# A change to a kernel

A Trainium2 kernel in Tile. Each change is traced through the code before it is run; then its result is given, and at the end why.

## The inputs

From the reference program:

~~~python
kernel_name = 'mk_seq_preln_d1_jaxref_r8_549cf1'
_drawn_inputs = setup_inputs
def setup_inputs(seed: int=0):
    np.random.seed(seed)
    _w = jnp.asarray
    def _L0_attn_setup():
        import jax, jax.numpy as jnp
        import numpy as np
        EPS = 1e-05
        HEADS = 16
        DIM_HEAD = 64
        SCALE = DIM_HEAD ** (-0.5)
        def _layernorm(x, g, b):
            mu = jnp.mean(x, axis=-1, keepdims=True)
            var = jnp.var(x, axis=-1, keepdims=True)
            return (x - mu) * jax.lax.rsqrt(var + EPS) * g + b
        key = jax.random.key(seed)
        ks = jax.random.split(key, 4)
        b, n, dim = (2, 256, 128)
        inner = HEADS * DIM_HEAD
        x = jax.random.normal(ks[0], (b, n, dim), dtype=jnp.float32)
        Wq = jax.random.normal(ks[1], (dim, inner), dtype=jnp.float32) * dim ** (-0.5)
        Wkv = jax.random.normal(ks[2], (dim, 2 * DIM_HEAD), dtype=jnp.float32) * dim ** (-0.5)
        Wo = jax.random.normal(ks[3], (inner, dim), dtype=jnp.float32) * inner ** (-0.5)
        return {'x': x, 'ln1_g': jnp.ones((dim,), jnp.float32), 'ln1_b': jnp.zeros((dim,), jnp.float32), 'Wq': Wq, 'Wkv': Wkv, 'Wo': Wo, 'ln2_g': jnp.ones((dim,), jnp.float32), 'ln2_b': jnp.zeros((dim,), jnp.float32)}
    _L0_attn_in = _L0_attn_setup()
    def _L0_ffn_setup():
        import jax, jax.numpy as jnp
        import numpy as np
        H = 128
        F = 512
        E = 8
        TOP_K = 2
        B, S = (1, 256)
        key = jax.random.key(seed)
        k0, k1, k2, k3 = jax.random.split(key, 4)
        hidden_states = jax.random.normal(k0, (B, S, H), dtype=jnp.float32)
        gate_w = jax.random.normal(k1, (E, H), dtype=jnp.float32) * 0.02
        gate_up_w = jax.random.normal(k2, (E, 2 * F, H), dtype=jnp.float32) * 0.02
        down_w = jax.random.normal(k3, (E, H, F), dtype=jnp.float32) * 0.02
        return {'hidden_states': hidden_states, 'gate_w': gate_w, 'gate_up_w': gate_up_w, 'down_w': down_w}
    _L0_ffn_in = _L0_ffn_setup()
    _d = {'L0_attn_x': _L0_attn_in['x'], 'L0_attn_ln1_g': _L0_attn_in['ln1_g'], 'L0_attn_ln1_b': _L0_attn_in['ln1_b'], 'L0_attn_Wq': _L0_attn_in['Wq'], 'L0_attn_Wkv': _L0_attn_in['Wkv'], 'L0_attn_Wo': _L0_attn_in['Wo'], 'L0_attn_ln2_g': _L0_attn_in['ln2_g'], 'L0_attn_ln2_b': _L0_attn_in['ln2_b'], 'L0_ffn_gate_w': _L0_ffn_in['gate_w'], 'L0_ffn_gate_up_w': _L0_ffn_in['gate_up_w'], 'L0_ffn_down_w': _L0_ffn_in['down_w']}
    _x0 = _d['L0_attn_x']
    _d['L0_attn_x'] = jax.random.normal(jax.random.fold_in(jax.random.key(seed), 1), (4, 512, 128), dtype=_x0.dtype)
    del _x0
    return _d
def setup_inputs(seed=0):
    import zlib
    import numpy as np
    out = dict(_drawn_inputs(seed))
    spreads = {'L0_attn_ln1_g': (1.0, 0.2),
     'L0_attn_ln1_b': (0.0, 0.1),
     'L0_attn_ln2_g': (1.0, 0.2),
     'L0_attn_ln2_b': (0.0, 0.1)}
    factors = {'L0_ffn_gate_w': 8.0, 'L0_ffn_gate_up_w': 8.0, 'L0_ffn_down_w': 8.0}
    for name, (base, spread) in spreads.items():
        noise = np.random.default_rng([zlib.crc32(name.encode()), seed]).standard_normal(out[name].shape)
        drawn = base * np.exp(spread * noise) if base else spread * noise
        out[name] = jnp.asarray(drawn.astype(out[name].dtype))
    for name, factor in factors.items():
        out[name] = (out[name] * factor).astype(out[name].dtype)
    return out
~~~

## The kernel

This version passes the check below.

~~~python
from contextlib import ExitStack
import concourse.bass as bass
import concourse.tile as tile
from concourse import mybir
from concourse.masks import make_identity
from concourse._compat import with_exitstack
F32 = mybir.dt.float32
I32 = mybir.dt.int32
U32 = mybir.dt.uint32
AF = mybir.ActivationFunctionType
ALU = mybir.AluOpType
AX = mybir.AxisListType
EPS = 1e-05
HEADS = 16
DH = 64
SCALE = DH ** (-0.5)
TURN = 3
TOP_K = 2
WIDE = 256
ROW = 144
NONE = 8192
@with_exitstack
def tile_attention_then_moe(
    ctx: ExitStack,
    tc: tile.TileContext,
    x: bass.AP,
    g1: bass.AP,
    b1: bass.AP,
    wq: bass.AP,
    wkv: bass.AP,
    wo: bass.AP,
    g2: bass.AP,
    b2: bass.AP,
    gate_t: bass.AP,
    gu_t: bass.AP,
    down_t: bass.AP,
    out: bass.AP,
):
    nc = tc.nc
    P = 128
    B, S, D = x.shape
    NT = S // P
    NP = HEADS // 2
    E, F2 = gu_t.shape[1:]
    F = F2 // 2
    NF = F // P
    const = ctx.enter_context(tc.tile_pool(name="const", bufs=1))
    p2 = ctx.enter_context(tc.tile_pool(name="p2", bufs=2))
    p1 = ctx.enter_context(tc.tile_pool(name="p1", bufs=1))
    once = ctx.enter_context(tc.tile_pool(name="once", bufs=1))
    p5 = ctx.enter_context(tc.tile_pool(name="p5", bufs=5))
    p3 = ctx.enter_context(tc.tile_pool(name="p3", bufs=3))
    small = ctx.enter_context(tc.tile_pool(name="small", bufs=4))
    ps_sc = ctx.enter_context(tc.tile_pool(name="ps_sc", bufs=2, space=bass.MemoryType.PSUM))
    ps_tp = ctx.enter_context(tc.tile_pool(name="ps_tp", bufs=3, space=bass.MemoryType.PSUM))
    ps_av = ctx.enter_context(tc.tile_pool(name="ps_av", bufs=1, space=bass.MemoryType.PSUM))
    N = B * S
    NCH = WIDE // P
    GROUPS = [(b, range(NT)) for b in range(B - 1)]
    GROUPS += [(B - 1, range(NT - 1)), (B - 1, range(NT - 1, NT))]
    FULL = []
    n = 0
    for b, ts in GROUPS:
        n += len(ts) * P * TOP_K
        FULL.append(max(0, (n - E * (WIDE - 1) + WIDE - 1) // WIDE))
    STARTS = [0] + FULL[:-1]
    TILES = STARTS[-1] + (n - STARTS[-1] * WIDE + E * (WIDE - 1)) // WIDE
    STARTS.append(TILES)
    spare = E * N
    dram = ctx.enter_context(tc.tile_pool(name="dram", bufs=1, space=bass.MemoryType.DRAM))
    slots = dram.tile([E * N + WIDE, ROW], F32, tag="slots", name="slots")
    parts = dram.tile([TOP_K * N, D], F32, tag="parts", name="parts")
    xs = []
    for b in range(B):
        xb = const.tile([P, NT, D], F32, tag=f"x{b}", name=f"x{b}")
        nc.sync.dma_start(xb, x[b].rearrange("(p c) d -> p c d", p=P))
        xs.append(xb)
    g1_sb = const.tile([P, 1], F32, tag="g1", name="g1_sb")
    b1_sb = const.tile([P, 1], F32, tag="b1", name="b1_sb")
    nc.scalar.dma_start(g1_sb, g1.rearrange("(p o) -> p o", o=1))
    nc.scalar.dma_start(b1_sb, b1.rearrange("(p o) -> p o", o=1))
    wkk = const.tile([P, 2, DH], F32, tag="wkk", name="wkk")
    wv = const.tile([P, DH], F32, tag="wv", name="wv")
    for j in range(2):
        nc.scalar.dma_start(wkk[:, j, :], wkv[:, 0:DH])
    nc.scalar.dma_start(wv, wkv[:, DH : 2 * DH])
    wq_sb = const.tile([P, NP, P], F32, tag="wq", name="wq_sb")
    nc.scalar.dma_start(wq_sb, wq.rearrange("d (c i) -> d c i", i=P))
    wo_sb = const.tile([P, NP, D], F32, tag="wo", name="wo_sb")
    nc.sync.dma_start(wo_sb, wo.rearrange("(c p) d -> p c d", p=P))
    g2_sb = const.tile([P, D], F32, tag="g2", name="g2_sb")
    b2_sb = const.tile([P, D], F32, tag="b2", name="b2_sb")
    nc.sync.dma_start(g2_sb, g2.partition_broadcast(P))
    nc.sync.dma_start(b2_sb, b2.partition_broadcast(P))
    gate_sb = const.tile([P, E], F32, tag="gate", name="gate_sb")
    nc.sync.dma_start(gate_sb, gate_t)
    ident = const.tile([P, P], F32, tag="ident", name="ident")
    make_identity(nc, ident)
    neg_half = const.tile([P, NT], F32, tag="neg_half", name="neg_half")
    nc.gpsimd.memset(neg_half, -0.5)
    rank = const.tile([P, NT, E], F32, tag="rank", name="rank")
    for e in range(E):
        nc.gpsimd.memset(rank[:, :, e : e + 1], float(E - e))
    below = const.tile([P, 2, P], F32, tag="below", name="below")
    nc.gpsimd.memset(below, 1.0)
    nc.gpsimd.affine_select(
        below[:, 0, :], below[:, 0, :], [[1, P]], ALU.is_gt, 0.0, base=0, channel_multiplier=-1
    )
    def numbers(what, shape, pattern, base=0, channel=0):
        t = const.tile(shape, F32, tag=what, name=what)
        nc.gpsimd.iota(
            t, pattern, base=base, channel_multiplier=channel, allow_small_or_imprecise_dtypes=True
        )
        return t
    token = numbers("token", [P, B, NT], [[TOP_K * S, B], [1, NT]], base=-NONE, channel=TOP_K * NT)
    first = numbers("first", [P, E], [[N, E]])
    expert = numbers("expert", [P, E], [[1, E]])
    tile_no = numbers("tile_no", [P, TILES], [[1, TILES]])
    tile_at = numbers("tile_at", [P, TILES], [[WIDE, TILES]], base=-spare)
    full = numbers("full", [P, N // WIDE + 1], [[WIDE, N // WIDE + 1]])
    upto = const.tile([P, E, E], F32, tag="upto", name="upto")
    nc.gpsimd.memset(upto, 1.0)
    nc.gpsimd.affine_select(
        upto, upto, [[1, E], [-1, E]], ALU.is_ge, 0.0, base=0, channel_multiplier=0
    )
    free = const.tile([P, E], F32, tag="free", name="free")
    nc.gpsimd.tensor_copy(free, first)
    taken = const.tile([P, E], F32, tag="taken", name="taken")
    nc.gpsimd.tensor_copy(taken, first)
    gap = const.tile([1, 1], F32, tag="gap", name="gap")
    PER = 10
    assert (E * N + WIDE) % (PER * P) == 0
    blank = const.tile([P, PER, ROW], F32, tag="blank", name="blank")
    nc.gpsimd.memset(blank, 0.0)
    for g in range(0, (E * N + WIDE) // P, PER):
        nc.sync.dma_start(
            slots[g * P : (g + PER) * P, :].rearrange("(g p) d -> p g d", p=P), blank
        )
    def normalize(dst, src, tag):
        n = src.shape[1]
        st = small.tile([P, n, 6], F32, tag="st", name=f"st_{tag}")
        mv = small.tile([P, n, 2], F32, tag="mv", name=f"mv_{tag}")
        for c in range(n):
            nc.vector.bn_stats(st[:, c, :], src[:, c, :])
        yield
        for c in range(n):
            nc.vector.bn_aggr(mv[:, c, :], st[:, c, :])
        ve = small.tile([P, n], F32, tag="ve", name=f"ve_{tag}")
        nc.vector.tensor_scalar_add(ve, mv[:, :, 1], EPS)
        rstd = small.tile([P, n], F32, tag="rstd", name=f"rstd_{tag}")
        nc.gpsimd.tensor_tensor(rstd, ve, neg_half[:, 0:n], ALU.pow)
        yield
        for c in range(n):
            nc.gpsimd.tensor_scalar(
                dst[:, c, :], src[:, c, :], mv[:, c, 0:1], rstd[:, c : c + 1],
                ALU.subtract, ALU.mult,
            )
        yield
    def apart(others, scatter):
        for other in others + (read if others is filled else []):
            tc.declare_no_dep(scatter.ins, other.ins, reason="each token's rows are its own")
        others.append(scatter)
        nc.gpsimd.memset(gap, 0.0)
    def follow(ins, scatters):
        for scatter in scatters:
            tc.add_manual_dep(
                ins.ins, scatter.ins.name,
                mybir.DependencyInfo(mybir.DependencyClass.Sync, mybir.DependencyReason.DATA),
                reason="reads what was scattered",
            )
    def project(b):
        y = p2.tile([P, NT, D], F32, tag="ln", name=f"y_{b}")
        yield from normalize(y, xs[b], f"a{b}")
        xn = p2.tile([P, NT, D], F32, tag="ln", name=f"xn_{b}")
        yield from normalize(xn, y, f"b{b}")
        yield
        tp = ps_tp.tile([P, NT, P], F32, tag="tp", name=f"tp_x_{b}")
        for c in range(NT):
            nc.tensor.transpose(tp[:, c, :], xn[:, c, :], ident)
        xnT = p1.tile([P, NT, P], F32, tag="xnT", name=f"xnT_{b}")
        nc.vector.tensor_scalar(xnT, tp, g1_sb, b1_sb, ALU.mult, ALU.add)
        xnT_flat = xnT.rearrange("p c t -> p (c t)")
        yield
        kp = ps_tp.tile([P, S], F32, tag="tp", name=f"kp_{b}")
        nc.tensor.matmul(kp, wkk.rearrange("p j d -> p (j d)"), xnT_flat, start=True, stop=True)
        kT = p2.tile([P, S], F32, tag="kT", name=f"kT_{b}")
        nc.scalar.copy(kT, kp)
        yield
        vp = ps_tp.tile([P, NT, DH], F32, tag="tp", name=f"vp_{b}")
        for c in range(NT):
            nc.tensor.matmul(vp[:, c, :], xnT[:, c, :], wv, start=True, stop=True)
        v = p2.tile([P, NT, DH], F32, tag="v", name=f"v_{b}")
        nc.vector.tensor_copy(v, vp)
        yield
        qT = p2.tile([P, NP, S], F32, tag="qT", name=f"qT_{b}")
        for c in range(NP):
            qp = ps_tp.tile([P, S], F32, tag="tp", name=f"qp_{b}_{c}")
            nc.tensor.matmul(qp, wq_sb[:, c, :], xnT_flat, start=True, stop=True)
            nc.scalar.mul(qT[:, c, :], qp, SCALE)
            if c == NP - 1:
                qkv[b] = qT, kT, v
            yield
    def scores(b, p, t):
        qT, kT, _ = qkv[b]
        sc = ps_sc.tile([P, 2, S], F32, tag="sc", name=f"sc_{b}_{p}_{t}")
        for j in range(2):
            half = slice(j * DH, (j + 1) * DH)
            nc.tensor.matmul(
                sc[:, j, :], qT[half, p, t * P : (t + 1) * P], kT[half, :], start=True, stop=True
            )
        return sc
    def weigh(b, p, t, sc):
        nmax = small.tile([P, 2], F32, tag="nmax", bufs=6, name=f"nmax_{b}_{p}_{t}")
        nc.vector.tensor_reduce(nmax, sc, AX.X, ALU.max, negate=True)
        ex = p5.tile([P, 2, S], F32, tag="ex", name=f"ex_{b}_{p}_{t}")
        den = small.tile([P, 2], F32, tag="den", bufs=6, name=f"den_{b}_{p}_{t}")
        for j in range(2):
            nc.scalar.activation(
                ex[:, j, :], sc[:, j, :], AF.Exp, bias=nmax[:, j : j + 1],
                accum_out=den[:, j : j + 1],
            )
        return ex, den
    def divide(b, p, t, ex, den):
        rden = small.tile([P, 2], F32, tag="rden", bufs=6, name=f"rden_{b}_{p}_{t}")
        nc.vector.reciprocal(rden, den)
        nc.gpsimd.tensor_scalar_mul(ex[:, 0, :], ex[:, 0, :], rden[:, 0:1])
        nc.vector.tensor_scalar_mul(ex[:, 1, :], ex[:, 1, :], rden[:, 1:2])
    def turn(b, p, t, i, ex, exT):
        for j in range(2):
            tp = ps_tp.tile([P, NT, P], F32, tag="tp", name=f"tp_{b}_{p}_{t}_{j}")
            for c in range(NT):
                nc.tensor.transpose(tp[:, c, :], ex[:, j, c * P : (c + 1) * P], ident)
            at = exT[:, j, :, i * P : (i + 1) * P]
            if j == 0:
                nc.scalar.copy(at, tp)
            else:
                nc.vector.tensor_copy(at, tp)
    def values(g, p, exT, oT):
        b, ts = GROUPS[g]
        n = len(ts)
        v = qkv[b][2]
        if n > 1:
            av = ps_av.tile([P, n * P], F32, tag="av", name=f"av_{g}_{p}")
        else:
            av = ps_tp.tile([P, P], F32, tag="tp", name=f"av_{g}_{p}")
        for c in range(NT):
            if c * n // NT != (c - 1) * n // NT and c > 0:
                yield
            for j in range(2):
                nc.tensor.matmul(
                    av[j * DH : (j + 1) * DH, :], v[:, c, :], exT[:, j, c, :],
                    start=(c == 0), stop=(c == NT - 1),
                )
        nc.scalar.copy(oT[:, p, :], av)
        if p == NP - 1:
            others.append(output(g, oT))
        yield
    def output(g, oT):
        n = len(GROUPS[g][1])
        y = p1.tile([P, n, D], F32, tag="y", name=f"y_at_{g}")
        for i in range(n):
            yp = ps_tp.tile([P, D], F32, tag="tp", name=f"yp_{g}_{i}")
            for c in range(NP):
                nc.tensor.matmul(
                    yp, oT[:, c, i * P : (i + 1) * P], wo_sb[:, c, :],
                    start=(c == 0), stop=(c == NP - 1),
                )
            nc.scalar.copy(y[:, i, :], yp)
            yield
        yield from between(g, y)
        yield
        yield from route(g, *hs.pop(g))
        yield from plan(g)
    def advance(rows):
        while rows:
            if next(rows[0], rows) is not rows:
                return
            rows.pop(0)
    def attention():
        steps = [
            (g, b, p, t, i) for g, (b, ts) in enumerate(GROUPS)
            for p in range(NP) for i, t in enumerate(ts)
        ]
        begin = {}
        for i, (g, b, p, t, _) in enumerate(steps):
            begin.setdefault(b, i)
        held, exTs, oTs, rows, aheads, n = {}, {}, {}, [], [], NT
        tiles = experts()
        for _ in project(0):
            pass
        for i in range(len(steps) + TURN + 2):
            if i < len(steps):
                _, b, p, t, _ = steps[i]
                held[i] = [scores(b, p, t)]
            else:
                next(tiles)
            if 0 <= i - TURN < len(steps):
                g, b, p, t, at = steps[i - TURN]
                n = len(GROUPS[g][1])
                while n == 1 and rows:
                    advance(rows)
                if at == 0:
                    exTs[g, p] = p2.tile([P, 2, NT, n * P], F32, tag="exT", name=f"exT_{g}_{p}")
                turn(b, p, t, at, held.pop(i - TURN)[0], exTs[g, p])
            advance(rows)
            if 0 <= i - TURN < len(steps) and at == n - 1:
                if p == 0:
                    oTs[g] = p1.tile([P, NP, n * P], F32, tag="oT" if n > 1 else "oT1", name=f"oT_{g}")
                rows.append(values(g, p, exTs.pop((g, p)), oTs[g]))
            if i < len(steps):
                _, b, p, t, _ = steps[i]
                held[i] = weigh(b, p, t, *held[i])
            if 0 <= i - 1 < len(steps):
                divide(*steps[i - 1][1:4], *held[i - 1])
            for b in range(1, B):
                if i == begin[b - 1] + NT:
                    aheads.append(project(b))
            for _ in range(2 if i >= len(steps) - NP else 1):
                advance(others)
            advance(aheads)
        for _ in tiles:
            for _ in range(2):
                advance(others)
    def between(g, y):
        b, ts = GROUPS[g]
        n = len(ts)
        xg = xs[b][:, ts[0] : ts[-1] + 1, :]
        yn = p2.tile([P, n, D], F32, tag="ln2", name=f"yn_{g}")
        yield from normalize(yn, y, f"c{g}")
        nc.gpsimd.tensor_tensor(yn, yn, g2_sb.unsqueeze(1).to_broadcast([P, n, D]), ALU.mult)
        nc.gpsimd.tensor_tensor(yn, yn, b2_sb.unsqueeze(1).to_broadcast([P, n, D]), ALU.add)
        yield
        nc.gpsimd.tensor_tensor(xg, xg, yn, ALU.add)
        yield
        hn = p2.tile([P, n, ROW], F32, tag="hn", name=f"hn_{g}")
        yield from normalize(hn[:, :, 0:D], xg, f"d{g}")
        yield
        tp = ps_tp.tile([P, n, P], F32, tag="tp", name=f"tp_h_{g}")
        for c in range(n):
            nc.tensor.transpose(tp[:, c, :], hn[:, c, 0:D], ident)
        hT = p1.tile([P, n, P], F32, tag="hT", name=f"hT_{g}")
        nc.vector.tensor_copy(hT, tp)
        hs[g] = hn, hT
    def route(g, hn, hT):
        b, ts = GROUPS[g]
        n = len(ts)
        def t1(what):
            return small.tile([P, n], F32, tag=what, name=f"{what}_{g}")
        def t8(what):
            return small.tile([P, n, E], F32, tag=what, name=f"{what}_{g}")
        def wide(a):
            return a.unsqueeze(2).to_broadcast([P, n, E])
        hits = small.tile([P, TOP_K, n, E], F32, tag="hits", bufs=2, name=f"hits_{g}")
        def first_largest(a, what, hit):
            m, eq, r = t1("m_" + what), t8("eq_" + what), t1("r_" + what)
            nc.vector.tensor_reduce(m, a, AX.X, ALU.max)
            nc.vector.tensor_tensor(eq, a, wide(m), ALU.is_equal)
            nc.vector.tensor_tensor(eq, eq, rank[:, 0:n, :], ALU.mult)
            nc.vector.tensor_reduce(r, eq, AX.X, ALU.max)
            nc.vector.tensor_tensor(hit, eq, wide(r), ALU.is_equal)
        lp = ps_tp.tile([P, n, E], F32, tag="tp", name=f"lp_{g}")
        for c in range(n):
            nc.tensor.matmul(lp[:, c, :], hT[:, c, :], gate_sb, start=True, stop=True)
        yield
        lmax, lg, pr, ssum, rsum = t1("lmax"), t8("lg"), t8("pr"), t1("ssum"), t1("rsum")
        nc.vector.tensor_reduce(lmax, lp, AX.X, ALU.max)
        nc.vector.tensor_tensor(lg, lp, wide(lmax), ALU.subtract)
        nc.scalar.activation(pr, lg, AF.Exp)
        nc.vector.tensor_reduce(ssum, pr, AX.X, ALU.add)
        nc.vector.reciprocal(rsum, ssum)
        nc.vector.tensor_tensor(pr, pr, wide(rsum), ALU.mult)
        yield
        first_largest(pr, "a", hits[:, 0])
        yield
        rest = t8("rest")
        nc.vector.scalar_tensor_tensor(rest, hits[:, 0], -2.0, pr, ALU.mult, ALU.add)
        first_largest(rest, "b", hits[:, 1])
        yield
        top = t8("top")
        nc.vector.tensor_tensor(top, hits[:, 0], hits[:, 1], ALU.add)
        yield
        cp = ps_tp.tile([P, 2, n, E], F32, tag="tp", name=f"cp_{g}")
        for i in range(2):
            nc.tensor.matmul(cp[:, i], below[:, i, :], top, start=True, stop=True)
        yield
        won, tsum, trec = t8("won"), t1("tsum"), t1("trec")
        nc.vector.tensor_tensor(won, top, pr, ALU.mult)
        nc.vector.tensor_reduce(tsum, won, AX.X, ALU.add)
        nc.vector.reciprocal(trec, tsum)
        nc.vector.tensor_tensor(hn[:, :, D : D + E], won, wide(trec), ALU.mult)
        nc.vector.tensor_tensor(top, top, wide(token[:, b, ts[0] : ts[-1] + 1]), ALU.mult)
        nc.vector.scalar_tensor_tensor(
            hn[:, :, D + E :], hits[:, 1], float(NT), top, ALU.mult, ALU.add
        )
        yield
        at = t8("at")
        for c in range(n):
            nc.vector.tensor_tensor(at[:, c, :], free, cp[:, 0, c, :], ALU.add)
            nc.vector.tensor_tensor(free, free, cp[:, 1, c, :], ALU.add)
        nc.vector.tensor_tensor(
            hits, hits, at.unsqueeze(1).to_broadcast([P, TOP_K, n, E]), ALU.mult
        )
        slot = small.tile([P, TOP_K, n], F32, tag="slot", bufs=2, name=f"slot_{g}")
        nc.vector.tensor_reduce(slot, hits, AX.X, ALU.add)
        index = small.tile([P, TOP_K, n], U32, tag="index", bufs=2, name=f"index_{g}")
        nc.vector.tensor_copy(index, slot)
        for c in range(n):
            yield
            for k in range(TOP_K):
                apart(filled, nc.gpsimd.indirect_dma_start(
                    slots, bass.IndirectOffsetOnAxis(ap=index[:, k, c : c + 1], axis=0),
                    hn[:, c, :], None,
                ))
    def plan(g):
        T = STARTS[g + 1] - STARTS[g]
        if T == 0:
            return
        last = g == len(GROUPS) - 1
        def t8(what, n):
            return once.tile([P, n, E], F32, tag=what, name=f"{what}_{g}")
        def t1(what):
            return once.tile([P, E], F32, tag=what, name=f"{what}_{g}")
        def over(a, n):
            return a.unsqueeze(1).to_broadcast([P, n, E])
        def across(a, n):
            return a.unsqueeze(2).to_broadcast([P, a.shape[1], n])
        count = t1("count")
        nc.vector.tensor_tensor(count, free, taken, ALU.subtract)
        more = once.tile([P, E, N // WIDE], F32, tag="more", name=f"more_{g}")
        nc.vector.tensor_tensor(
            more, across(count, N // WIDE),
            full[:, 0 if last else 1 :][:, 0 : N // WIDE].unsqueeze(1).to_broadcast(
                [P, E, N // WIDE]
            ), ALU.is_gt if last else ALU.is_ge,
        )
        need = t1("need")
        nc.vector.tensor_reduce(need, more, AX.X, ALU.add)
        sums = t8("sums", E)
        nc.vector.tensor_tensor(sums, over(need, E), upto, ALU.mult)
        ends = t1("ends")
        nc.vector.tensor_reduce(ends, sums, AX.X, ALU.add)
        yield
        begins = t1("begins")
        nc.vector.tensor_tensor(begins, ends, need, ALU.subtract)
        mine = const.tile([P, T, E], F32, tag=f"mine{g}", name=f"mine_{g}")
        past = t8("past", T)
        no = tile_no[:, 0:T]
        nc.vector.tensor_tensor(mine, across(no, E), over(begins, T), ALU.is_ge)
        nc.vector.tensor_tensor(past, across(no, E), over(ends, T), ALU.is_ge)
        nc.vector.tensor_tensor(mine, mine, past, ALU.subtract)
        yield
        shift = t1("shift")
        nc.vector.scalar_tensor_tensor(shift, begins, -float(WIDE), taken, ALU.mult, ALU.add)
        which = once.tile([P, 2, T], F32, tag="which", name=f"which_{g}")
        nc.vector.tensor_tensor(past, mine, over(expert, T), ALU.mult)
        nc.vector.tensor_reduce(which[:, 0, :], past, AX.X, ALU.add)
        yield
        where = t8("where", T)
        nc.vector.tensor_tensor(where, across(tile_at[:, 0:T], E), over(shift, T), ALU.add)
        nc.vector.tensor_tensor(where, where, mine, ALU.mult)
        nc.vector.tensor_reduce(which[:, 1, :], where, AX.X, ALU.add)
        nc.vector.tensor_scalar_add(which[:, 1, :], which[:, 1, :], float(spare))
        table = const.tile([P, 2, T], I32, tag=f"table{g}", name=f"table_{g}")
        nc.vector.tensor_copy(table, which)
        if not last:
            tiles = t1("tiles")
            nc.vector.tensor_reduce(tiles, mine.rearrange("p t e -> p e t"), AX.X, ALU.add)
            nc.vector.scalar_tensor_tensor(taken, tiles, float(WIDE), taken, ALU.mult, ALU.add)
        for t in range(T):
            plans[STARTS[g] + t] = (
                mine[:, t : t + 1, :], table[0:1, 0, t : t + 1], table[0:1, 1, t : t + 1],
                list(filled),
            )
    def experts():
        GF = S // WIDE
        def value(at, most):
            return nc.values_load(
                at, engines=[mybir.EngineType.SP], min_val=0, max_val=most,
                skip_runtime_bounds_check_because="plan() bounds it: a tile is of an expert or spare",
            )
        got = {}
        def load(t):
            while t not in plans:
                assert others
                advance(others)
            mine, e_at, slot_at, scatters = plans[t]
            e = value(e_at, E - 1)
            at = value(slot_at, spare)
            gu = p2.tile([P, F2], F32, tag="gu", name=f"gu_{t}")
            dn = p2.tile([P, NF, D], F32, tag="down", name=f"down_{t}")
            xt = p3.tile([P, NCH, ROW], F32, tag="xt", name=f"xt_{t}")
            def weights():
                nc.sync.dma_start(gu, gu_t[:, bass.ds(e, 1), :].rearrange("p o f -> p (o f)"))
                nc.sync.dma_start(dn, down_t[:, bass.ds(e, 1)].rearrange("p o f d -> p (o f) d"))
            if t in STARTS:
                weights()
            rows = nc.sync.dma_start(
                xt, slots[bass.ds(at, WIDE), :].rearrange("(c p) d -> p c d", p=P)
            )
            follow(rows, scatters)
            for scatter in filled[len(scatters) :]:
                tc.declare_no_dep(rows.ins, scatter.ins, reason="to slots that no tile has yet")
            read.append(rows)
            if t not in STARTS:
                weights()
            got[t] = xt, gu, dn
        def prepare(t):
            xt, gu, dn = got[t]
            tp = ps_tp.tile([P, NCH, P], F32, tag="tp", name=f"tp_e_{t}")
            for c in range(NCH):
                nc.tensor.transpose(tp[:, c, :], xt[:, c, 0:D], ident)
            xT = p2.tile([P, NCH * P], F32, tag="xeT", name=f"xeT_{t}")
            nc.scalar.copy(xT, tp.rearrange("p c t -> p (c t)"))
            of = small.tile([P, NCH, 2, E], F32, tag="of", name=f"of_{t}")
            nc.vector.tensor_tensor(
                of, xt[:, :, D:].rearrange("p c (i e) -> p c i e", i=2),
                plans[t][0].unsqueeze(1).to_broadcast([P, NCH, 2, E]), ALU.mult,
            )
            w = small.tile([P, NCH, 2], F32, tag="w", name=f"w_{t}")
            nc.vector.tensor_reduce(w, of, AX.X, ALU.add)
            row = small.tile([P, NCH], U32, tag="row", name=f"row_{t}")
            nc.vector.tensor_scalar_add(row, w[:, :, 1], float(NONE))
            act = p2.tile([P, NF, WIDE], F32, tag="act", name=f"act_{t}")
            got[t] = xT, gu, dn, w, row, act
        def up(t, f0):
            xT, gu, act = got[t][0], got[t][1], got[t][5]
            ps = ps_sc.tile([P, 2, GF, WIDE], F32, tag="sc", name=f"gu_{t}_{f0}")
            for g in range(GF):
                for j in range(2):
                    at = j * F + (f0 + g) * P
                    nc.tensor.matmul(
                        ps[:, j, g, :], gu[:, at : at + P], xT, start=True, stop=True
                    )
            ge = p3.tile([P, GF, WIDE], F32, tag="ge", name=f"ge_{t}_{f0}")
            nc.scalar.activation(ge, ps[:, 0], AF.Gelu)
            nc.vector.tensor_tensor(act[:, f0 : f0 + GF, :], ge, ps[:, 1], ALU.mult)
        def down(t):
            _, _, dn, w, row, act = got.pop(t)
            ps = ps_tp.tile([P, NCH, D], F32, tag="tp", name=f"dn_{t}")
            for c in range(NCH):
                for f in range(NF):
                    nc.tensor.matmul(
                        ps[:, c, :], act[:, f, c * P : (c + 1) * P], dn[:, f, :],
                        start=(f == 0), stop=(f == NF - 1),
                    )
            y = p3.tile([P, NCH, D], F32, tag="ye", name=f"ye_{t}")
            nc.vector.tensor_tensor(
                y, ps, w[:, :, 0:1].to_broadcast([P, NCH, D]), ALU.mult
            )
            for c in range(NCH):
                apart(added, nc.gpsimd.indirect_dma_start(
                    parts, bass.IndirectOffsetOnAxis(ap=row[:, c : c + 1], axis=0),
                    y[:, c, :], None, bounds_check=TOP_K * N - 1, oob_is_err=False,
                ))
        load(0)
        load(1)
        prepare(0)
        for t in range(TILES):
            up(t, 0)
            yield
            if t > 0:
                down(t - 1)
                if t + 1 < TILES:
                    load(t + 1)
                yield
            if t + 1 < TILES:
                prepare(t + 1)
            for f0 in range(GF, NF, GF):
                up(t, f0)
                yield
        down(TILES - 1)
        both = parts.rearrange("(b p r) d -> b p r d", b=B, p=P)
        yy = p2.tile([P, B, TOP_K * NT, D], F32, tag="qT", name="yy")
        for b in range(B):
            follow(nc.sync.dma_start(yy[:, b], both[b]), added)
        for b in range(B):
            for k in range(TOP_K):
                nc.vector.tensor_tensor(
                    xs[b], xs[b], yy[:, b, k * NT : (k + 1) * NT], ALU.add
                )
            nc.scalar.dma_start(out[b].rearrange("(p c) d -> p c d", p=P), xs[b])
    hs, qkv, plans, others = {}, {}, {}, []
    filled, added = [], []
    read = []
    with tc.manual_schedule():
        attention()
_OUT = ((4, 512, 128), "float32")
def kernel(**inputs):
    import numpy as _np
    import concourse.bacc as _bacc
    import concourse.tile as _tile
    from concourse import mybir as _mybir
    from concourse.bass_utils import run_bass_kernel_spmd as _run
    def given(name):
        return _np.asarray(inputs["L0_" + name])
    gate_up, down = given("ffn_gate_up_w"), given("ffn_down_w")
    E, D, F = down.shape
    laid = {
        "x": given("attn_x"),
        "ln1_g": given("attn_ln1_g"),
        "ln1_b": given("attn_ln1_b"),
        "wq": given("attn_Wq"),
        "wkv": given("attn_Wkv"),
        "wo": given("attn_Wo"),
        "ln2_g": given("attn_ln2_g"),
        "ln2_b": given("attn_ln2_b"),
        "gate_t": given("ffn_gate_w").T,
        "gate_up_t": gate_up.transpose(2, 0, 1),
        "down_t": down.transpose(0, 2, 1).reshape(E, F // 128, 128, D).transpose(2, 0, 1, 3),
    }
    nc = _bacc.Bacc("TRN2", target_bir_lowering=False, num_devices=1)
    arrays, args = {}, []
    for name, a in laid.items():
        a = _np.ascontiguousarray(a)
        arrays[f"in_{name}_dram"] = a
        args.append(nc.dram_tensor(f"in_{name}_dram", a.shape, _mybir.dt.from_np(a.dtype), kind="ExternalInput").ap())
    args.append(nc.dram_tensor("out_0_dram", _OUT[0], _mybir.dt.from_np(_np.dtype(_OUT[1])), kind="ExternalOutput").ap())
    with _tile.TileContext(nc) as tc:
        tile_attention_then_moe(tc, *args)
    r = _run(nc, [arrays], core_ids=[0])
    return r.results[0]["out_0_dram"]
~~~

## The check

Each version is built for the chip and then run in the instruction-level simulator with its race detector on. The run must end, and the outputs must be finite and agree with the reference within bounds. A version can fail by a data race, a semaphore race, a deadlock, NaN or inf, wrong values, a read of memory that it has not written, or a refusal by the build. The simulator fills memory that was never written with NaN and refuses most reads of bytes that still belong to an earlier tile. Tile gives a tile its slot at its first write; tiles of one tag take their slots in the order in which the code first writes them, while other ready work may be reordered; a deadlock over slots is found when the kernel is built.

## Change 1, to the kernel above

~~~diff
--- before.py
+++ after.py
@@ -14,7 +14,9 @@
 HEADS = 16
 DH = 64
 SCALE = DH ** (-0.5)
-TURN = 3
+TURN = 5
+PE, MORE_PE, MORE = (True, False), (True, True), (False, True)
+REST = (False, False)
 TOP_K = 2
 WIDE = 256
 ROW = 144
@@ -48,7 +50,8 @@
     p2 = ctx.enter_context(tc.tile_pool(name="p2", bufs=2))
     p1 = ctx.enter_context(tc.tile_pool(name="p1", bufs=1))
     once = ctx.enter_context(tc.tile_pool(name="once", bufs=1))
-    p5 = ctx.enter_context(tc.tile_pool(name="p5", bufs=5))
+    p6 = ctx.enter_context(tc.tile_pool(name="p6", bufs=7))
+    p11 = ctx.enter_context(tc.tile_pool(name="p11", bufs=11))
     p3 = ctx.enter_context(tc.tile_pool(name="p3", bufs=3))
     small = ctx.enter_context(tc.tile_pool(name="small", bufs=4))
     ps_sc = ctx.enter_context(tc.tile_pool(name="ps_sc", bufs=2, space=bass.MemoryType.PSUM))
@@ -57,7 +60,7 @@
     N = B * S
     NCH = WIDE // P
     GROUPS = [(b, range(NT)) for b in range(B - 1)]
-    GROUPS += [(B - 1, range(NT - 1)), (B - 1, range(NT - 1, NT))]
+    GROUPS += [(B - 1, range(NT // 2)), (B - 1, range(NT // 2, NT))]
     FULL = []
     n = 0
     for b, ts in GROUPS:
@@ -130,32 +133,36 @@
     gap = const.tile([1, 1], F32, tag="gap", name="gap")
     PER = 10
     assert (E * N + WIDE) % (PER * P) == 0
-    blank = const.tile([P, PER, ROW], F32, tag="blank", name="blank")
+    blank = p2.tile([P, PER, ROW], F32, tag="qT", name="blank")
     nc.gpsimd.memset(blank, 0.0)
     for g in range(0, (E * N + WIDE) // P, PER):
         nc.sync.dma_start(
             slots[g * P : (g + PER) * P, :].rearrange("(g p) d -> p g d", p=P), blank
         )
-    def normalize(dst, src, tag):
+    def normalize(dst, src, tag, twice=False, apply=nc.gpsimd):
         n = src.shape[1]
         st = small.tile([P, n, 6], F32, tag="st", name=f"st_{tag}")
         mv = small.tile([P, n, 2], F32, tag="mv", name=f"mv_{tag}")
         for c in range(n):
             nc.vector.bn_stats(st[:, c, :], src[:, c, :])
-        yield
+        yield MORE
         for c in range(n):
             nc.vector.bn_aggr(mv[:, c, :], st[:, c, :])
         ve = small.tile([P, n], F32, tag="ve", name=f"ve_{tag}")
-        nc.vector.tensor_scalar_add(ve, mv[:, :, 1], EPS)
+        if twice:
+            nc.vector.tensor_scalar(ve, mv[:, :, 1], 1.0 + EPS, EPS * EPS, ALU.mult, ALU.add)
+        else:
+            nc.vector.tensor_scalar_add(ve, mv[:, :, 1], EPS)
         rstd = small.tile([P, n], F32, tag="rstd", name=f"rstd_{tag}")
         nc.gpsimd.tensor_tensor(rstd, ve, neg_half[:, 0:n], ALU.pow)
-        yield
+        yield MORE
         for c in range(n):
-            nc.gpsimd.tensor_scalar(
+            if c > 0 and c % 2 == 0:
+                yield MORE
+            apply.tensor_scalar(
                 dst[:, c, :], src[:, c, :], mv[:, c, 0:1], rstd[:, c : c + 1],
                 ALU.subtract, ALU.mult,
             )
-        yield
     def apart(others, scatter):
         for other in others + (read if others is filled else []):
             tc.declare_no_dep(scatter.ins, other.ins, reason="each token's rows are its own")
@@ -169,37 +176,38 @@
                 reason="reads what was scattered",
             )
     def project(b):
-        y = p2.tile([P, NT, D], F32, tag="ln", name=f"y_{b}")
-        yield from normalize(y, xs[b], f"a{b}")
         xn = p2.tile([P, NT, D], F32, tag="ln", name=f"xn_{b}")
-        yield from normalize(xn, y, f"b{b}")
-        yield
+        yield from normalize(
+            xn, xs[b], f"a{b}", twice=True, apply=nc.gpsimd if b > 0 else nc.vector
+        )
+        yield PE
         tp = ps_tp.tile([P, NT, P], F32, tag="tp", name=f"tp_x_{b}")
         for c in range(NT):
             nc.tensor.transpose(tp[:, c, :], xn[:, c, :], ident)
         xnT = p1.tile([P, NT, P], F32, tag="xnT", name=f"xnT_{b}")
         nc.vector.tensor_scalar(xnT, tp, g1_sb, b1_sb, ALU.mult, ALU.add)
         xnT_flat = xnT.rearrange("p c t -> p (c t)")
-        yield
+        yield PE
         kp = ps_tp.tile([P, S], F32, tag="tp", name=f"kp_{b}")
         nc.tensor.matmul(kp, wkk.rearrange("p j d -> p (j d)"), xnT_flat, start=True, stop=True)
         kT = p2.tile([P, S], F32, tag="kT", name=f"kT_{b}")
-        nc.scalar.copy(kT, kp)
-        yield
-        vp = ps_tp.tile([P, NT, DH], F32, tag="tp", name=f"vp_{b}")
-        for c in range(NT):
-            nc.tensor.matmul(vp[:, c, :], xnT[:, c, :], wv, start=True, stop=True)
+        nc.vector.tensor_copy(kT, kp)
         v = p2.tile([P, NT, DH], F32, tag="v", name=f"v_{b}")
-        nc.vector.tensor_copy(v, vp)
-        yield
         qT = p2.tile([P, NP, S], F32, tag="qT", name=f"qT_{b}")
+        if b > 0:
+            yield PE
         for c in range(NP):
             qp = ps_tp.tile([P, S], F32, tag="tp", name=f"qp_{b}_{c}")
             nc.tensor.matmul(qp, wq_sb[:, c, :], xnT_flat, start=True, stop=True)
             nc.scalar.mul(qT[:, c, :], qp, SCALE)
-            if c == NP - 1:
-                qkv[b] = qT, kT, v
-            yield
+            qkv[b] = qT, kT, v
+            yield PE
+            if c == 0:
+                vp = ps_tp.tile([P, NT, DH], F32, tag="tp", name=f"vp_{b}")
+                for t in range(NT):
+                    nc.tensor.matmul(vp[:, t, :], xnT[:, t, :], wv, start=True, stop=True)
+                nc.vector.tensor_copy(v, vp)
+                yield PE
     def scores(b, p, t):
         qT, kT, _ = qkv[b]
         sc = ps_sc.tile([P, 2, S], F32, tag="sc", name=f"sc_{b}_{p}_{t}")
@@ -209,10 +217,12 @@
                 sc[:, j, :], qT[half, p, t * P : (t + 1) * P], kT[half, :], start=True, stop=True
             )
         return sc
-    def weigh(b, p, t, sc):
+    def largest(b, p, t, sc):
         nmax = small.tile([P, 2], F32, tag="nmax", bufs=6, name=f"nmax_{b}_{p}_{t}")
         nc.vector.tensor_reduce(nmax, sc, AX.X, ALU.max, negate=True)
-        ex = p5.tile([P, 2, S], F32, tag="ex", name=f"ex_{b}_{p}_{t}")
+        return sc, nmax
+    def weigh(b, p, t, sc, nmax):
+        ex = p6.tile([P, 2, S], F32, tag="ex", name=f"ex_{b}_{p}_{t}")
         den = small.tile([P, 2], F32, tag="den", bufs=6, name=f"den_{b}_{p}_{t}")
         for j in range(2):
             nc.scalar.activation(
@@ -239,10 +249,7 @@
         b, ts = GROUPS[g]
         n = len(ts)
         v = qkv[b][2]
-        if n > 1:
-            av = ps_av.tile([P, n * P], F32, tag="av", name=f"av_{g}_{p}")
-        else:
-            av = ps_tp.tile([P, P], F32, tag="tp", name=f"av_{g}_{p}")
+        av = ps_av.tile([P, n * P], F32, tag="av", name=f"av_{g}_{p}")
         for c in range(NT):
             if c * n // NT != (c - 1) * n // NT and c > 0:
                 yield
@@ -251,96 +258,125 @@
                     av[j * DH : (j + 1) * DH, :], v[:, c, :], exT[:, j, c, :],
                     start=(c == 0), stop=(c == NT - 1),
                 )
-        nc.scalar.copy(oT[:, p, :], av)
+        oT[p] = p11.tile([P, n * P], F32, tag="oT", name=f"oT_{g}_{p}")
+        nc.scalar.copy(oT[p], av)
         if p == NP - 1:
-            others.append(output(g, oT))
+            others.append([output(g, oT), PE])
         yield
     def output(g, oT):
         n = len(GROUPS[g][1])
-        y = p1.tile([P, n, D], F32, tag="y", name=f"y_at_{g}")
+        y = p2.tile([P, n, D], F32, tag="y", name=f"y_at_{g}")
         for i in range(n):
             yp = ps_tp.tile([P, D], F32, tag="tp", name=f"yp_{g}_{i}")
             for c in range(NP):
                 nc.tensor.matmul(
-                    yp, oT[:, c, i * P : (i + 1) * P], wo_sb[:, c, :],
+                    yp, oT[c][:, i * P : (i + 1) * P], wo_sb[:, c, :],
                     start=(c == 0), stop=(c == NP - 1),
                 )
             nc.scalar.copy(y[:, i, :], yp)
-            yield
+            yield MORE_PE if i < n - 1 else REST
         yield from between(g, y)
-        yield
         yield from route(g, *hs.pop(g))
-        yield from plan(g)
-    def advance(rows):
-        while rows:
-            if next(rows[0], rows) is not rows:
-                return
-            rows.pop(0)
+    def advance(queue, on_pe=None, most=1):
+        for row in list(queue):
+            while on_pe is None or row[1][0] == on_pe:
+                try:
+                    row[1] = next(row[0]) or REST
+                except StopIteration:
+                    queue.remove(row)
+                    break
+                most -= 1
+                if most == 0 or not row[1][1]:
+                    return
     def attention():
         steps = [
             (g, b, p, t, i) for g, (b, ts) in enumerate(GROUPS)
             for p in range(NP) for i, t in enumerate(ts)
         ]
+        end = len(steps)
         begin = {}
         for i, (g, b, p, t, _) in enumerate(steps):
             begin.setdefault(b, i)
-        held, exTs, oTs, rows, aheads, n = {}, {}, {}, [], [], NT
+        held, exTs, oTs, rows, aheads = {}, {}, {}, [], []
         tiles = experts()
-        for _ in project(0):
-            pass
-        for i in range(len(steps) + TURN + 2):
-            if i < len(steps):
-                _, b, p, t, _ = steps[i]
-                held[i] = [scores(b, p, t)]
+        aheads.append([project(0), REST])
+        while 0 not in qkv:
+            advance(aheads)
+        def score(i):
+            _, b, p, t, _ = steps[i]
+            held[i] = largest(b, p, t, scores(b, p, t))
+        def softmax(i):
+            held[i] = weigh(*steps[i][1:4], *held[i])
+        def pieces(on_pe):
+            if i >= end:
+                advance(others)
+            else:
+                advance(others, on_pe, 1 if i < begin[B - 1] else 2)
+                advance(aheads, on_pe)
+        for i in range(0, end + TURN, 2):
+            for b in range(1, B):
+                if i == begin[b - 1]:
+                    aheads.append([project(b), REST])
+            if i in (end - 4, end - 2):
+                next(tiles)
+            if i < end:
+                score(i)
             else:
                 next(tiles)
-            if 0 <= i - TURN < len(steps):
-                g, b, p, t, at = steps[i - TURN]
+            pieces(True)
+            for s in (i - TURN, i - TURN + 1):
+                if not 0 <= s < end:
+                    continue
+                g, b, p, t, at = steps[s]
                 n = len(GROUPS[g][1])
-                while n == 1 and rows:
-                    advance(rows)
                 if at == 0:
                     exTs[g, p] = p2.tile([P, 2, NT, n * P], F32, tag="exT", name=f"exT_{g}_{p}")
-                turn(b, p, t, at, held.pop(i - TURN)[0], exTs[g, p])
+                turn(b, p, t, at, held.pop(s)[0], exTs[g, p])
+                if at == n - 1:
+                    oT = oTs.setdefault(g, [None] * NP)
+                    rows.append([values(g, p, exTs.pop((g, p)), oT), REST])
+            if i < end:
+                softmax(i)
+            if 0 < i <= end:
+                divide(*steps[i - 1][1:4], *held[i - 1])
+            pieces(False)
+            if i < end:
+                score(i + 1)
+                softmax(i + 1)
+            else:
+                next(tiles)
             advance(rows)
-            if 0 <= i - TURN < len(steps) and at == n - 1:
-                if p == 0:
-                    oTs[g] = p1.tile([P, NP, n * P], F32, tag="oT" if n > 1 else "oT1", name=f"oT_{g}")
-                rows.append(values(g, p, exTs.pop((g, p)), oTs[g]))
-            if i < len(steps):
-                _, b, p, t, _ = steps[i]
-                held[i] = weigh(b, p, t, *held[i])
-            if 0 <= i - 1 < len(steps):
-                divide(*steps[i - 1][1:4], *held[i - 1])
-            for b in range(1, B):
-                if i == begin[b - 1] + NT:
-                    aheads.append(project(b))
-            for _ in range(2 if i >= len(steps) - NP else 1):
-                advance(others)
-            advance(aheads)
+            advance(rows)
+            if i < end:
+                divide(*steps[i][1:4], *held[i])
+            pieces(False)
+        while rows:
+            advance(rows)
         for _ in tiles:
-            for _ in range(2):
-                advance(others)
+            advance(others, None, 3)
     def between(g, y):
         b, ts = GROUPS[g]
         n = len(ts)
         xg = xs[b][:, ts[0] : ts[-1] + 1, :]
         yn = p2.tile([P, n, D], F32, tag="ln2", name=f"yn_{g}")
         yield from normalize(yn, y, f"c{g}")
+        yield MORE
         nc.gpsimd.tensor_tensor(yn, yn, g2_sb.unsqueeze(1).to_broadcast([P, n, D]), ALU.mult)
+        yield MORE
         nc.gpsimd.tensor_tensor(yn, yn, b2_sb.unsqueeze(1).to_broadcast([P, n, D]), ALU.add)
-        yield
+        yield MORE
         nc.gpsimd.tensor_tensor(xg, xg, yn, ALU.add)
         yield
         hn = p2.tile([P, n, ROW], F32, tag="hn", name=f"hn_{g}")
         yield from normalize(hn[:, :, 0:D], xg, f"d{g}")
-        yield
+        yield PE
         tp = ps_tp.tile([P, n, P], F32, tag="tp", name=f"tp_h_{g}")
         for c in range(n):
             nc.tensor.transpose(tp[:, c, :], hn[:, c, 0:D], ident)
         hT = p1.tile([P, n, P], F32, tag="hT", name=f"hT_{g}")
         nc.vector.tensor_copy(hT, tp)
         hs[g] = hn, hT
+        yield PE
     def route(g, hn, hT):
         b, ts = GROUPS[g]
         n = len(ts)
@@ -366,23 +402,37 @@
         nc.vector.tensor_reduce(lmax, lp, AX.X, ALU.max)
         nc.vector.tensor_tensor(lg, lp, wide(lmax), ALU.subtract)
         nc.scalar.activation(pr, lg, AF.Exp)
+        yield
         nc.vector.tensor_reduce(ssum, pr, AX.X, ALU.add)
         nc.vector.reciprocal(rsum, ssum)
         nc.vector.tensor_tensor(pr, pr, wide(rsum), ALU.mult)
-        yield
+        yield MORE
         first_largest(pr, "a", hits[:, 0])
-        yield
+        yield MORE
         rest = t8("rest")
         nc.vector.scalar_tensor_tensor(rest, hits[:, 0], -2.0, pr, ALU.mult, ALU.add)
         first_largest(rest, "b", hits[:, 1])
-        yield
         top = t8("top")
         nc.vector.tensor_tensor(top, hits[:, 0], hits[:, 1], ALU.add)
-        yield
+        yield PE
         cp = ps_tp.tile([P, 2, n, E], F32, tag="tp", name=f"cp_{g}")
         for i in range(2):
             nc.tensor.matmul(cp[:, i], below[:, i, :], top, start=True, stop=True)
         yield
+        at = t8("at")
+        for c in range(n):
+            nc.vector.tensor_tensor(at[:, c, :], free, cp[:, 0, c, :], ALU.add)
+            nc.vector.tensor_tensor(free, free, cp[:, 1, c, :], ALU.add)
+        yield MORE
+        hit_at = small.tile([P, TOP_K, n, E], F32, tag="hit_at", bufs=2, name=f"hit_at_{g}")
+        nc.vector.tensor_tensor(
+            hit_at, hits, at.unsqueeze(1).to_broadcast([P, TOP_K, n, E]), ALU.mult
+        )
+        slot = small.tile([P, TOP_K, n], F32, tag="slot", bufs=2, name=f"slot_{g}")
+        nc.vector.tensor_reduce(slot, hit_at, AX.X, ALU.add)
+        index = small.tile([P, TOP_K, n], U32, tag="index", bufs=2, name=f"index_{g}")
+        nc.vector.tensor_copy(index, slot)
+        yield MORE
         won, tsum, trec = t8("won"), t1("tsum"), t1("trec")
         nc.vector.tensor_tensor(won, top, pr, ALU.mult)
         nc.vector.tensor_reduce(tsum, won, AX.X, ALU.add)
@@ -392,25 +442,18 @@
         nc.vector.scalar_tensor_tensor(
             hn[:, :, D + E :], hits[:, 1], float(NT), top, ALU.mult, ALU.add
         )
-        yield
-        at = t8("at")
+        planning = plan(g)
         for c in range(n):
-            nc.vector.tensor_tensor(at[:, c, :], free, cp[:, 0, c, :], ALU.add)
-            nc.vector.tensor_tensor(free, free, cp[:, 1, c, :], ALU.add)
-        nc.vector.tensor_tensor(
-            hits, hits, at.unsqueeze(1).to_broadcast([P, TOP_K, n, E]), ALU.mult
-        )
-        slot = small.tile([P, TOP_K, n], F32, tag="slot", bufs=2, name=f"slot_{g}")
-        nc.vector.tensor_reduce(slot, hits, AX.X, ALU.add)
-        index = small.tile([P, TOP_K, n], U32, tag="index", bufs=2, name=f"index_{g}")
-        nc.vector.tensor_copy(index, slot)
-        for c in range(n):
-            yield
             for k in range(TOP_K):
+                yield MORE if c + k > 0 else REST
                 apart(filled, nc.gpsimd.indirect_dma_start(
                     slots, bass.IndirectOffsetOnAxis(ap=index[:, k, c : c + 1], axis=0),
                     hn[:, c, :], None,
                 ))
+                if c * TOP_K + k < 4:
+                    next(planning, None)
+        for _ in planning:
+            pass
     def plan(g):
         T = STARTS[g + 1] - STARTS[g]
         if T == 0:
@@ -466,6 +509,7 @@
             tiles = t1("tiles")
             nc.vector.tensor_reduce(tiles, mine.rearrange("p t e -> p e t"), AX.X, ALU.add)
             nc.vector.scalar_tensor_tensor(taken, tiles, float(WIDE), taken, ALU.mult, ALU.add)
+        yield
         for t in range(T):
             plans[STARTS[g] + t] = (
                 mine[:, t : t + 1, :], table[0:1, 0, t : t + 1], table[0:1, 1, t : t + 1],
@@ -554,7 +598,9 @@
                 ))
         load(0)
         load(1)
+        yield
         prepare(0)
+        yield
         for t in range(TILES):
             up(t, 0)
             yield
~~~

### Trace

1. The diff, hunk by hunk.
- `TURN` 3 to 5; labels `PE`, `MORE_PE`, `MORE`, `REST` are added.
- Pools: `ex` 5 to 7 slots; `oT` becomes eight tiles per group in an 11-slot pool.
- `GROUPS`: the last batch splits 2+2.
- `blank` moves to tag `qT`.
- `normalize`: `twice`, `apply`, labelled yields.
- `project`: one normalization, `kT` copied by VectorE, `qkv[b]` published after the first head pair.
- `weigh` splits into `largest` and `weigh`; `values` always uses `ps_av`.
- `output`: `y` gets two slots.
- `advance` and `attention`: two steps per trip, labelled queues.
- `route`: slot work earlier, new `hit_at`, `plan` interleaved with scatters. `plan` and `experts` gain yields.

2. Group arithmetic. Cumulative n is 1024, 2048, 3072, 3584, 4096. `FULL` gives 0, 1, 5, 7, 9; `STARTS` is [0,0,1,5,7,23] and `TILES` = 7 + (4096-1792+2040)//256 = 23. `tile_no` has 23 columns and the largest T is 16, so every slice fits.

3. Does `twice` keep the value? Two normalizations give var(1+eps)+eps² under the root, exactly `1.0 + EPS` and `EPS * EPS`. Closed by the algebra.

4. Can `scores` read an unwritten `qT[:, p]`? Batch 0: c=0 is done before the loop; trip i=0 does v, i=2 c=1, i=4 c=2, i=14 c=7. Pair 1 is first scored at i=4, pair 7 at i=28. Batch 1: its turn comes at i=16 (tp), 18 kp, 20 c=0, 22 v, 24 c=1, 30 c=4, 36 c=7; step 32 needs pair 0, step 36 pair 1. Batch 3 ends near i=88, before 96. Every read follows its write.

5. `ex` lifetimes. Trip i turns i-5 and i-4, then writes i and i+1: five live at most, seven slots. `divide` runs for i-1 and i, so each step once; step 127 is divided at i=128 and turned at i=132, the last trip. Tag `qT`: blank, qT_0, then qT_1 takes blank's slot after its DMAs; qT_2 first writes after step 31's scores. Nothing circular there.

6. `oT`: eleven slots leave three for the next group before the old eight are released. For group 2, `output(2)` runs its four `yp` pieces at i=104 and 106, while values(3,3), needing the twelfth tile, comes at i=110. In time.

7. `exT`, two slots. With n=4, values takes four resumes over two trips. With n=2, values(2,7), appended at i=100, ends at i=102, so values(3,0) runs at 104, one trip late ever after. At i=102 the turn of step 98 first writes exT(3,1) while (2,7) still awaits its c=2 and c=3 matmuls. ScalarE's copy waits; does PE reach those matmuls? Between lie step 98's transposes (two `tp` slots) and score(103) (a free `sc` slot), so PE reaches them. The starting kernel has this shape too: step 99 is turned at i=102 before values(2,7)'s fourth resume. No cycle there by this count.

8. The tail is tighter. From i=128 `pieces` ignores labels. Output(3): `yp` at 120, normalization pieces at 122 to 126, so at i=128 the first call does the last apply and the second does the `tp_h` transposes and `hT` copy. That trip's turn of step 124 awaits exT(4,4), read only by the later `advance(rows)`. Tiles A and B of `turn` and `tp_h` fill three `tp` slots, and `prepare(1)` asks for a fourth before values(4,4). If PE were held to written order this would close a circle. However, values(4,4) needs only v, exT(4,4) and av, all ready, and other ready work may be reordered around a first write lacking a slot. Only the order inside tag `tp` is fixed, and values is in tag `av`. So the matmuls may go ahead; whether `manual_schedule` forbids it is not in the printed lines. This remains the main doubt.

9. Held `lp` and `cp`. Each is written in `pieces(True)` and read in `pieces(False)`, with four `turn` tiles between. One held slot leaves two that rotate, since those copies release them without needing the read. Rows of different groups barely overlap: output(0) ends at i=74 while output(1) is at its `yp` pieces, so two are never held together.

10. `route` values. `hit_at` leaves `hits` intact, so `hits[:, 1]` in the `hn` row is still 0/1. `top` is multiplied by `token` after both the cp matmuls and `won`. `free` is complete before `plan` reads it; the next group's additions are traced later. Both `hn` column blocks are written before the first scatter.

11. `plan` against scatters. Four `next(planning)` calls stop at the new yield, and `for _ in planning` follows all scatters, so `list(filled)` holds all of this group's. `load` follows that list and declares independence only for later ones, whose slots lie beyond a full tile. load(0) needs plan(1) (done by i=100) and load(1) plan(2) (done at 122), at i=124. load(7) drives output(4); `while rows` has appended it first.

12. SBUF bytes per partition: const about 21520, p2 111104, p1 4096, ex 28672, oT 22528, p3 12672, small about 7216, once 1856: about 209660. Rounding small tiles to 32 bytes adds roughly 1500, near 211100. The Trainium skill's SBUF page gives 224 KiB less 16 KiB, about 208 KiB. It fits narrowly. PSUM: sc 4 banks, tp 3, av 1: eight.

13. Engines: GpSimd touches no PSUM in the new lines; the VectorE copy of `kp` writes SBUF with one PSUM input. The PSUM page allows both.

14. Weighing. No value or ordering fault was found. The riskiest access is the first write of `exT` at i=128 with `tp` full, closed by values(4,4) being ready in another tag; next is the narrow SBUF total. The forecast is a pass, with a build deadlock as the chief alternative.

Verdict before the run: it passes the check (chance of passing: 69 in 100).

### Result

The version deadlocked.

~~~text
DeadlockException: Deadlock detected!
Tile gu_2_4844 (needed by I-4848, InstDMACopy from kernel.py::537) is waiting for a slot of tag 'gu' of pool 'p2' (bufs=2); all of that tag's slots are held by gu_0_4520, gu_1_4532.
Tile exT_4_6_4718 (needed by I-4724, InstTensorCopy from kernel.py::245) is waiting for a slot of tag 'exT' of pool 'p2' (bufs=2); all of that tag's slots are held by exT_4_4_4555, exT_4_5_4639.
Tile tp_e_1_4740 (needed by I-4741, InstMatmult from kernel.py::555) is waiting for a slot of tag 'tp' of pool 'ps_tp' (bufs=3); all of that tag's slots are held by tp_3_6_2_0_4719, tp_3_6_2_1_4725, tp_h_3_4735.
If the tiles on a line above must be live at the same time, raise bufs= for their tag or give some of them another tag.
  line 664, in kernel: with _tile.TileContext(nc) as tc:
~~~

## Trying a fix

Step 8 found this circle: exT_4_6 needs the slot of exT_4_4, whose last readers, the matmuls of values(4,4), are written behind prepare(1). tp_e_1 cannot pass tp_h_3 and the two tp_3_6_2 tiles. The build did not move values(4,4) ahead; gu_2 is stuck behind.

~~~diff
--- before.py
+++ after.py
@@ -325,4 +325,7 @@
                 next(tiles)
             pieces(True)
+            if i >= end:
+                advance(rows)
+                advance(rows)
             for s in (i - TURN, i - TURN + 1):
                 if not 0 <= s < end:
@@ -346,6 +349,7 @@
             else:
                 next(tiles)
-            advance(rows)
-            advance(rows)
+            if i < end:
+                advance(rows)
+                advance(rows)
             if i < end:
                 divide(*steps[i][1:4], *held[i])
~~~

At i=128 and i=130 the two calls finish values(4,4) and values(4,5) before the turns that first write exT_4_6 and exT_4_7. At i=132 they finish values(4,6), and `while rows` finishes values(4,7), so output(4) is still queued before load(7). No tile or byte is added. The narrow SBUF total and a later order over tp, or a race the deadlock hid, remain the risks; a pass is likelier. Chance of passing: 80 in 100.

The patched version passed the check.

The run confirms that tracing the queued `values` rows before the tail's `turn` calls breaks the circle, although the patched version was not run on a chip. The patch cures the fault without an added wait, slot or tile. It gives up having the tail's transposes and `prepare(1)` ahead of those matmuls. The one-trip lag remains for `i < end`.

## Why change 1 failed

The rule that decides the case is that work written behind a blocked instruction of its engine cannot be counted on to free the slot that the block needs. The message does not state it. That it comes from `with tc.manual_schedule():` is likely, and the pass after a pure change of written order agrees with it.

Before the change, `while n == 1 and rows:` emptied the queue ahead of `turn` in the narrow last group. The change deleted that loop, and in groups of two its test would not have fired.

On a chip. The build stops while the instructions are being ordered, so no program exists and nothing reaches a chip.

The trace in hindsight. Step 8 went wrong. It found the very circle and dismissed it: "other ready work may be reordered around a first write lacking a slot". That the matmuls would pass `prepare(1)` on TensorE was assumed. Everything that `attention()` emits stands inside `with tc.manual_schedule():`, and the trace left its effect open yet rested the pass on the favourable reading.

Step 7 counted the one-trip lag correctly, then leaned on "The starting kernel has this shape too". It overlooked the deleted drain loop, which decides the tail and not trip 102.

Step 9's "Each is written in `pieces(True)`" fails for `lp_3`: from i=128 the labels are ignored, and it is written in that trip's last `pieces(False)`. Its "those copies release them without needing the read" speaks of the copies in `turn`, and at i=128 the copies of step 124 release nothing, since they wait for the slot of `exT_4_6`. The `hT` copy that would release `tp_h_3` stands on VectorE behind one of them. Step 14's closure falls with step 8.

To carry over. When a change to a kernel under `manual_schedule` shrinks a group or deletes a drain loop, recount how late each queued reader runs. Then walk each engine in written order at the trip where the next tile of that tag is first written, without crediting a ready instruction with overtaking a blocked one.
